# A change to a kernel

A Trainium2 kernel in raw Bass. Each change is traced through the code before it is run; then its result is given, and at the end why.

## The inputs

From the reference program:

~~~python
kernel_name = 'mk_decoder_preln_d1_seqx_r8_4a897d'
~~~

The reference program's inputs, by name, type and shape:

~~~text
x: float32 [32, 64, 512]
ctx_4096: float32 [32, 64, 512]
mask_1x1xSxS2_ff0: float32 [1, 1, 64, 64]
L0_attn_wq: float32 [512, 512]
L0_attn_wk: float32 [512, 128]
L0_attn_wv: float32 [512, 128]
L0_attn_wo: float32 [512, 512]
L0_xattn_Wq: float32 [4096, 512]
L0_xattn_Wk: float32 [1024, 512]
L0_xattn_Wv: float32 [1024, 512]
L0_xattn_Wo: float32 [512, 4096]
L0_xattn_q_norm_w: float32 [128]
L0_xattn_k_norm_w: float32 [128]
L0_ffn_gate_w: float32 [512, 8]
L0_ffn_up_w: float32 [512, 1024]
L0_ffn_down_w: float32 [1024, 512]
L0_ffn_fc1_w: float32 [512, 256]
L0_ffn_fc2_w: float32 [256, 512]
L0_ffn_expert_w: float32 [256, 256]
L0_ffn_ln_gamma: float32 [512]
L0_ffn_ln_beta: float32 [512]
~~~

## The kernel

This version passes the check below. Parts that the changes do not touch are left out, as marked.

~~~python
from contextlib import ExitStack
import numpy as np
import concourse.bass as bass
from concourse import mybir
F32 = mybir.dt.float32
FR = mybir.dt.float32r
BF16 = mybir.dt.bfloat16
ALU = mybir.AluOpType
ACT = mybir.ActivationFunctionType
AX_X = mybir.AxisListType.X
P = 128
D = 512
KC = D // P
SEQ = 64
BATCH = 32
HALVES = 2
HALF = BATCH * SEQ // HALVES
NT = HALF // P
NSEQ = HALF // SEQ
NG = 8
REP = 4
# ... lines 22 to 27 left out
COLS = 512
UNITS1 = NSEQ * 2
# ... lines 30 to 36 stand in the diff
URING = 6
SRING = 3
W_KV, W_Q, W_O, W_OT = 0, 1024, 3072, 5120
W_H = 4096
PIECES = [(W_KV, 512), (W_KV + 512, 512), (W_Q, 1024), (W_Q + 1024, 1024), (W_O, 1024), (W_O + 1024, 1024)]
# ... lines 42 to 52 stand in the diff
           "*ln6 *ln7 *ctx6 *ctx7 " + SELF_END)
LAST = FFN + " latt3 up30 up31 up32 up33"
def numbered(names, first):
    return {name.strip("*"): first + n for n, name in enumerate(names.split())
            if name[0] == "*" or name in SELF_END.split()}
def ffn_numbered(names):
# ... lines 59 to 64 stand in the diff
    def __init__(self, sem, n0, n1, n2, n3, by=1):
        self.sem, self.n0, self.n1, self.n2, self.n3, self.by = sem, n0, n1, n2, n3, by
class Place:
    def __init__(self, stage, half, turn=None):
        self.stage, self.half, self.turn = stage, half, turn
    def at(self, c, k):
        value = c.n0 + k
        if self.stage > 1:
            value += c.n1
        if self.stage > 2:
            value += NG * c.n2
        value = self.half * (c.by * (c.n1 + NG * c.n2 + c.n3)) + c.by * value
        if self.stage == 2 and c.n2:
            value = self.turn * (c.by * c.n2) + value
        return value
    def piece(self, n):
        first = self.half * N_PIECES + (0, 6, 6 + 6 * NG)[self.stage - 1] + n
        return first, (self.turn * 6 + first if self.stage == 2 else first)
    def slot(self, n):
        return self.piece(n)[0] % SRING
    def landed(self, n):
        loads = 16 * (self.piece(n)[0] // SRING + 1)
        return self.turn * (16 * 6 // SRING) + loads if self.stage == 2 else loads
def decoder_block(nc, x_in, ctx_in, mask_in, w_self, w_cross, qn_in, kn_in, w_ffn,
                  f1g_in, expt_in, fc2_in, gamma_in, beta_in, out):
    with ExitStack() as stack:
        def sb(name, shape, dt=F32):
            return stack.enter_context(nc.sbuf_tensor(name, shape, dt))
        def bank(name):
            return stack.enter_context(nc.psum_tensor(name, [P, COLS], F32))
        credited = []
        def count(name, n0, n1, n2, n3, by=1):
            c = Count(stack.enter_context(nc.semaphore(name)), n0, n1, n2, n3, by)
            if n0:
                credited.append(c)
            return c
        x = sb("x", [P, NT, D])
        xn_hi, xn_lo = sb("xn_hi", [P, KC, HALF], FR), sb("xn_lo", [P, KC, HALF], FR)
        cx_hi, cx_lo = sb("cx_hi", [P, KC, HALF], FR), sb("cx_lo", [P, KC, HALF], FR)
        dn_hi = cx_hi[:].rearrange("p k t -> p (k t)")
        dn_lo = cx_lo[:].rearrange("p k t -> p (k t)")
        w_hi, w_lo = sb("w_hi", [P, 6144], FR), sb("w_lo", [P, 6144], FR)
# ... lines 107 to 115 stand in the diff
        w23_hi, w23_lo = sb("w23_hi", [P, 2, D], FR), sb("w23_lo", [P, 2, D], FR)
        f1g_hi, f1g_lo = sb("f1g_hi", [P, KC, LAT + NE], FR), sb("f1g_lo", [P, KC, LAT + NE], FR)
# ... lines 118 to 128 stand in the diff
        gsel = sb("gsel", [P, NG])
        mhalf = sb("mhalf", [P, 16])
        bn = sb("bn", [P, NT, 6])
# ... lines 132 to 137 left out
        q1t = qb[:].rearrange("p (b l r q) -> p b l r q", l=2, r=REP, q=SEQ // 2)
# ... lines 139 to 156 left out
        ht_lo = w_lo[:, W_H:W_H + 2048].rearrange("p (f t) -> p f t", f=INNER // P)
        acc = [bank("acc0"), bank("acc1")]
# ... lines 159 to 167 stand in the diff
        gaps_clear = count("gaps_clear", 0, 1, 0, 0)
        const_ld, const_made, wqk_made, w23_rdy, w23_hi_done, w23_lo_done, f1g_hi_done, f1g_lo_done = (
            count(n, 0, 0, 0, 0) for n in ("const_ld", "const_made", "wqk_made", "w23_rdy", "w23_hi_done",
# ... lines 171 to 177 left out
        w_lo_done = stack.enter_context(nc.semaphore("w_lo_done"))
        zone_clear = count("zone_clear", 0, 0, 0, 0)
        acc_rdy = count("acc_rdy", 1, ACC1, TURN, ACC3)
        acc_free = [count(f"acc_free{i}", 1, ACC1 // 2, TURN // 2, ACC3 // 2) for i in range(2)]
        ctx_hi_done = count("ctx_hi_done", 0, NT, 0, 0)
        ln_bn, ln_aggr, ln_veps, ln_rstd, ln_xn, ln_hi_done = (
            count(n, 0, 2 * NT, 0, NT) for n in ("ln_bn", "ln_aggr", "ln_veps", "ln_rstd", "ln_xn", "ln_hi_done"))
        q_sum = count("q_sum", 2, 0, NT, 0)
        k_sum = count("k_sum", 2, 0, CHUNKS, 0)
# ... lines 187 to 193 stand in the diff
        sc_rdy, s_add, s_max, s_sub, s_exp, s_sum, s_rec, s_nrm, pt_rdy, pt_done = (
            count(n, 1, UNITS1, CHUNKS, 0) for n in ("sc_rdy", "s_add", "s_max", "s_sub", "s_exp", "s_sum",
                                                     "s_rec", "s_nrm", "pt_rdy", "pt_done"))
        ot_hi_done = count("ot_hi_done", 0, NT, CHUNKS, 0)
        ot_lo_done = count("ot_lo_done", 2, NT, CHUNKS, 0)
        ot_hi_half, ot_lo_half = (count(n, 0, 0, 0, CHUNKS - 1) for n in ("ot_hi_half", "ot_lo_half"))
        y_rdy = count("y_rdy", 1, NT, NT, NT)
        y_free = count("y_free", 2, NT, NT, NT)
        hsq_done, ht_hi_done, ht_lo_done = (
            count(n, 0, 0, 0, 4 * CHUNKS) for n in ("hsq_done", "ht_hi_done", "ht_lo_done"))
        latt_hi_done = count("latt_hi_done", 0, 0, 0, CHUNKS)
        top_done, route_done, y_bn, y_aggr, y_ve, y_rs, xb_done, x_out = (
            count(n, 0, 0, 0, NT) for n in ("top_done", "route_done", "y_bn", "y_aggr", "y_ve", "y_rs",
# ... lines 207 to 219 stand in the diff
                return (w_hi, w_lo)[part][:, at:at + width], width
            if n in (3, 4, 5, 7):
# ... lines 222 to 225 left out
        def evacuated(eng, at, n):
            eng.wait_ge(acc_free[n % 2].sem, at(acc_free[n % 2], n // 2 + 1))
        def tile_of(a, i):
            return a[:, :, i * P:(i + 1) * P]
        def carry_wait_dve():
            nc.vector.memset(scrap[:, 0:1], 0.0)
        def blocks(columns):
            return columns[:].rearrange("p (k t) -> p k t", k=4)
        def by_sequence(columns):
            return columns.rearrange("p (b h q) -> p b h q", b=2, h=REP)
        def by_head(columns):
            return columns.rearrange("p (h b q) -> p b h q", b=2, h=REP)
        def spread(small, count_, width):
# ... lines 239 to 246 stand in the diff
        def _(sp):
            def load_constants():
                sp.dma_start(qrow, qn_in.rearrange("d o -> o d").to_broadcast([P, HD2])).then_inc(const_ld.sem, 16)
# ... lines 250 to 258 left out
                sp.dma_start(beta[:], beta_in.to_broadcast([P, D])).then_inc(const_ld.sem, 16)
            def load_piece(place, source, n):
                first, number = place.piece(n)
                if first >= SRING:
                    sp.wait_ge(w_lo_done, number - SRING + 1)
                width = source.shape[-1]
                sp.dma_start(stage[:, place.slot(n), 0:width], source).then_inc(w_ld[place.slot(n)], 16)
# ... lines 266 to 334 left out
        def _(pe):
# ... lines 336 to 342 left out
            def pieces_split(place, last):
                pe.wait_ge(w_hi_done, place.piece(last)[1] + 1)
                pe.wait_ge(w_lo_done, place.piece(last)[1] + 1)
            def transpose_tile(at, n, source):
                to = acc_bank(at, n)
                for k in range(4):
                    ins = nc.tensor.transpose(to[:, k * P:(k + 1) * P], source[:, k * P:(k + 1) * P], ident[:])
                ins.then_inc(acc_rdy.sem, 1)
# ... lines 351 to 353 left out
            def project_kv(at, n, m, a_hi, a_lo):
                to = acc_bank(at, n)
                for t in range(2):
                    i = 2 * m + t
                    for k in range(KC):
                        w = slice(W_KV + k * 256, W_KV + (k + 1) * 256)
                        ins = split_mm(to[:, t * 256:(t + 1) * 256],
                                       a_hi[:, k, i * P:(i + 1) * P], a_lo[:, k, i * P:(i + 1) * P],
# ... lines 362 to 376 stand in the diff
                    pe.wait_ge(ot_hi_done.sem, at(ot_hi_done, made))
                    pe.wait_ge(ot_lo_done.sem, at(ot_lo_done, made))
                    pe.wait_ge(y_free.sem, at(y_free, free))
                hi, lo = (blocks(o[:, i % 2, :]) for o in (ot_hi, ot_lo))
                w = slice(W_O + h * D, W_O + (h + 1) * D)
                ins = split_mm(to[:], hi[:, h], lo[:, h], w_hi[:, w], w_lo[:, w], h == 0, h == REP - 1)
                if h == REP - 1:
                    ins.then_inc(y_rdy.sem, 1)
            def project_out(at, i, made):
                for h in range(REP):
                    project_part(at, i, made, h, y[i % 2], i - 1)
# ... lines 388 to 398 left out
            def project_chunk_q(place, k):
                if k % CHUNKS == 0:
                    pieces_split(place, 6 * (k // CHUNKS) + 3)
                for t in range(2):
                    i = 2 * (k % CHUNKS) + t
                    to = acc_bank(*use(place, k, C_Q + t))
# ... lines 405 to 416 left out
            def self_kv(half, m):
                at = Place(1, half).at
                to = proj_bank(half, f"kv{m}")
# ... lines 420 to 429 left out
                ins.then_inc(proj_rdy.sem, 1)
            def self_query_part(half, n, k):
                at = Place(1, half).at
                s, r = n // REP, n % REP
                if n == 0 and k % 2 == 0:
                    pieces_split(Place(1, half), 2 + k // 2)
                if r == 0 and k == 0:
                    for i in range(4 * s, 4 * s + 4):
                        evacuated(pe, at, A1[half][f"ln{i}"])
# ... lines 439 to 444 stand in the diff
                w = slice(W_Q + k * D + r * P, W_Q + k * D + (r + 1) * P)
                ins = split_mm(to[:], w_hi[:, w], w_lo[:, w],
# ... lines 447 to 453 stand in the diff
            def transpose_ctx(half, i):
# ... lines 455 to 496 left out
            def self_attention(half):
                place = Place(1, half)
                at = place.at
                def transpose_keys(m):
                    pe.wait_ge(proj_out.sem, at(proj_out, PROJ[half][f"kv{2 * m + 1}"] + 1))
                    to = acc_bank(at, A1[half][f"kt{m}"])
                    for k in range(4):
                        ins = nc.tensor.transpose(to[:, k * P:(k + 1) * P], kv[:, 4 * m + k, 0:P], ident[:])
                    ins.then_inc(acc_rdy.sem, 1)
# ... lines 506 to 508 left out
                    pe.wait_ge(w23_lo_done.sem, 2)
# ... lines 510 to 533 stand in the diff
                        to = ot1[32 * k:32 * (k + 1)].rearrange("p (b r l q) -> p b l r q", b=2, r=REP, l=2)
                        ins = nc.tensor.matmul(to[:, b % 2, l], vbd[:, b % 4, k, :],
                                               probt[:, u % 2, k * P:(k + 1) * P], start=True, stop=True)
# ... lines 537 to 540 left out
                self_queries(half, 5)
# ... lines 542 to 590 stand in the diff
                pe.wait_ge(qt_done.sem, at(qt_done, k + 1))
                pe.wait_ge(sib_done.sem, at(sib_done, k + 1))
                pe.wait_ge(s_add.sem, at(s_add, k))
                pe.wait_ge(ot_lo_done.sem, at(ot_lo_done, max(k - 1, 0) if after is None else after))
                for t in range(2):
                    for j in range(4):
                        for i in range(4):
                            rows = slice(32 * i, 32 * (i + 1))
# ... lines 599 to 604 left out
                ins.then_inc(sc_rdy.sem, 1)
            def transpose_probs2(at, k, tile):
                pe.wait_ge(s_nrm.sem, at(s_nrm, k + 1))
                pe.wait_ge(y_free.sem, at(y_free, tile + 1))
                for n in range(4):
                    ins = nc.tensor.transpose(y[0][:, n * P:(n + 1) * P], prob[:, k % PRING, n * P:(n + 1) * P],
                                              ident[:])
                ins.then_inc(pt_rdy.sem, 1)
            def values2(place, k, scored):
# ... lines 614 to 617 left out
                for t in range(2):
                    for b in range(2):
                        rows = slice(b * SEQ, (b + 1) * SEQ)
# ... lines 621 to 640 left out
            def last_turn_and_ffn(half):
# ... lines 642 to 644 left out
                def up(q, m):
# ... lines 646 to 650 left out
                    to = acc_bank(at, A3[half][f"up{q}{m}"])
# ... lines 652 to 657 left out
                def latent(q):
                    for t in range(2):
                        to = acc_bank(at, A3[half][f"lat{q}{t}"])
# ... lines 661 to 666 left out
                def transpose_latent(q):
                    for t in range(2):
                        evacuated(pe, at, A3[half][f"lat{q}{t}"])
                    to = acc_bank(at, A3[half][f"latt{q}"])
# ... lines 671 to 760 left out
        def _(act):
            def split_piece(place, n):
                act.wait_ge(w_ld[place.slot(n)], place.landed(n))
                target, width = piece_target(place.stage, n, 0)
                nc.scalar.copy(target, stage[:, place.slot(n), 0:width]).then_inc(w_hi_done, 1)
            def transposed_hi(at, n, target, done):
                act.wait_ge(acc_rdy.sem, at(acc_rdy, n + 1))
                nc.scalar.copy(target, blocks(acc[n % 2])).then_inc(done.sem, 1)
            def exps(at, u, buffer):
                act.wait_ge(s_sub.sem, at(s_sub, u + 1))
                nc.scalar.activation(prob[:, buffer, :], prob[:, buffer, :], ACT.Exp).then_inc(s_exp.sem, 1)
            def unit_exps(at, u):
                act.wait_ge(s_sub.sem, at(s_sub, u + 1))
                pr = seen(u, u % URING)
# ... lines 775 to 781 stand in the diff
                at, n = use(place, k, C_KV)
                act.wait_ge(acc_rdy.sem, at(acc_rdy, n + 1))
# ... lines 784 to 787 left out
                nc.scalar.activation(ksq[:, k % 2], whole[:, :, 0:P], ACT.Square).then_inc(acc_free[n % 2].sem, 1)
            def queries(place, k, t):
                at, n = use(place, k, C_Q + t)
                act.wait_ge(acc_rdy.sem, at(acc_rdy, n + 1))
# ... lines 792 to 795 left out
                nc.scalar.activation(qsq[:, t], blocks(acc[n % 2]), ACT.Square).then_inc(acc_free[n % 2].sem, 1)
# ... lines 797 to 800 left out
            def self_kv(half, m):
                at, n = Place(1, half).at, PROJ[half][f"kv{m}"]
                act.wait_ge(proj_rdy.sem, at(proj_rdy, n + 1))
                nc.scalar.copy(kv[:, 2 * m:2 * m + 2, :], quad[:, n % 4].rearrange("p (t c) -> p t c", t=2)
                               ).then_inc(proj_out.sem, 1)
            def self_queries(half, q):
                at = Place(1, half).at
                s, r = q // REP, q % REP
                if s == 0:
# ... lines 810 to 815 stand in the diff
                    source, done = acc[n % 2][:], acc_free[n % 2]
                nc.scalar.mul(q1t[:, s * 8:(s + 1) * 8, :, r, :],
                              source.rearrange("p (b l q) -> p b l q", b=8, l=2), HD1 ** -0.5).then_inc(done.sem, 1)
# ... lines 819 to 853 left out
            def second_projections():
# ... lines 855 to 861 left out
                act.wait_ge(x_out.sem, Place(3, 0).at(x_out, NT))
# ... lines 863 to 875 left out
                self_kv(1, 3)
# ... lines 877 to 887 stand in the diff
                        act.wait_ge(proj_out.sem, at(proj_out, PROJ[half]["kv3"] + 1))
                    if b >= 4:
                        act.wait_ge(pv_done.sem, at(pv_done, 2 * b - 6))
                    rows = slice((b % 2) * SEQ, (b % 2 + 1) * SEQ)
                    values = kv[rows, b // 2, P:2 * P].rearrange("p (i g d) -> p g i d", i=4, g=2)
                    for g2 in range(2):
# ... lines 894 to 947 stand in the diff
                sibling_keys(first.at, 0)
                queries(first, 1, 1)
# ... lines 950 to 963 left out
            def evacuate_probs2(at, k):
                act.wait_ge(pt_rdy.sem, at(pt_rdy, k + 1))
                nc.scalar.copy(probt[:, k % 2, :], y[0][:]).then_inc(pt_done.sem, 1)
# ... lines 967 to 1094 left out
        def _(dve):
            def rest(target, whole, high):
                return nc.vector.tensor_tensor(target, whole, high.bitcast(F32), ALU.subtract)
# ... lines 1098 to 1141 left out
            def row_max(at, u, buffer):
                dve.wait_ge(s_add.sem, at(s_add, u + 1))
                nc.vector.tensor_reduce(pmax[:, buffer, :], prob[:, buffer, :].rearrange("p (g k) -> p g k", g=8),
                                        AX_X, ALU.max).then_inc(s_max.sem, 1)
            def sums(at, u, buffer):
                dve.wait_ge(s_exp.sem, at(s_exp, u + 1))
                nc.vector.tensor_reduce(psum_[:, buffer, :], prob[:, buffer, :].rearrange("p (g k) -> p g k", g=8),
                                        AX_X, ALU.add).then_inc(s_sum.sem, 1)
                dve.wait_ge(s_sum.sem, at(s_sum, u + 1))
                nc.vector.reciprocal(prec[:, buffer, :], psum_[:, buffer, :]).then_inc(s_rec.sem, 1)
            def output_lo(at, i):
                dve.wait_ge(ot_hi_done.sem, at(ot_hi_done, i + 1))
                rest(by_head(ot_lo[:, i % 2, :]), by_sequence(ot1), by_head(ot_hi[:, i % 2, :])
                     ).then_inc(ot_lo_done.sem, 1)
            def update_x(at, i):
                dve.wait_ge(y_rdy.sem, at(y_rdy, i + 1))
                nc.vector.tensor_tensor(x[:, i % NT, :], y[i % 2][:], x[:, i % NT, :], ALU.add).then_inc(y_free.sem, 1)
            def constants():
                dve.wait_ge(const_ld.sem, 16 * N_CONST)
# ... lines 1161 to 1168 stand in the diff
                    dve.wait_ge(w23_hi_done.sem, l + 1)
                    rest(w23_lo[:, l, :], y[l][:], w23_hi[:, l, :]).then_inc(w23_lo_done.sem, 1)
# ... lines 1171 to 1226 left out
            def key_squares(place, k):
                before, n = use(place, k, C_KV)
                evacuated(dve, before, n)
                nc.vector.tensor_reduce(qkss[:, k % 2, 2 * REP:], ksq[:, k % 2], AX_X, ALU.add).then_inc(k_sum.sem, 1)
            def query_squares(place, k, t):
                before, n = use(place, k, C_Q + t)
# ... lines 1233 to 1240 left out
            def scale_chunk(at, k):
                dve.wait_ge(qk_rs.sem, at(qk_rs, k + 1))
                c = k % CHUNKS
                for t in range(2):
                    keys = kv[:, 2 * c + t, 0:P]
# ... lines 1246 to 1248 left out
                q = qraw[:, t:t + 2].rearrange("p t h d -> p (t h) d")
                nc.vector.tensor_tensor(q, q, spread(qkrs[:, k % 2, 0:2 * REP], 2 * REP, HD2), ALU.mult
# ... lines 1251 to 1265 stand in the diff
                                            ).then_inc(s_max.sem, 1)
                def unit_sums(u):
                    dve.wait_ge(s_exp.sem, at(s_exp, u + 1))
                    nc.vector.tensor_reduce(psum_[:, u % URING, :], seen(u, u % URING), AX_X, ALU.add
                                            ).then_inc(s_sum.sem, 1)
                    dve.wait_ge(s_sum.sem, at(s_sum, u + 1))
# ... lines 1272 to 1324 stand in the diff
                key_squares(first, 1)
                query_squares(first, 1, 0)
# ... lines 1327 to 1344 left out
            def weights_lo(place, n):
                dve.wait_ge(w_lo_done, place.piece(n)[1])
                dve.wait_ge(w_hi_done, place.piece(n)[1] + 1)
                high, width = piece_target(place.stage, n, 0)
                low, _ = piece_target(place.stage, n, 1)
                rest(low, stage[:, place.slot(n), 0:width], high).then_inc(w_lo_done, 1)
# ... lines 1351 to 1555 left out
        def _(pool):
            def split_piece(place, n):
                pool.wait_ge(w_hi_done, place.piece(n)[1] + 1)
                high, width = piece_target(place.stage, n, 0)
                low, _ = piece_target(place.stage, n, 1)
                nc.gpsimd.tensor_tensor(low, stage[:, place.slot(n), 0:width], high.bitcast(F32), ALU.subtract
# ... lines 1562 to 1567 stand in the diff
                c = slice(strip * 256, (strip + 1) * 256)
                ins = nc.gpsimd.tensor_tensor(low[:, c], stage[:, place.slot(n), c], high[:, c].bitcast(F32),
                                              ALU.subtract)
                if (strip + 1) * 256 == width:
                    ins.then_inc(w_lo_done, 1)
            def rsqrt(target, source, width):
                return nc.gpsimd.tensor_tensor(target, source, mhalf[:, 0:width], ALU.pow)
            def layernorm_rstd(at, first, i):
                pool.wait_ge(ln_veps.sem, at(ln_veps, first + i + 1))
                rsqrt(rstd[:, i:i + 1], veps[:, i:i + 1], 1).then_inc(ln_rstd.sem, 1)
# ... lines 1578 to 1582 left out
            def normalise_probs(at, u, buffer):
                pool.wait_ge(s_rec.sem, at(s_rec, u + 1))
                pr = prob[:, buffer, :].rearrange("p (g k) -> p g k", g=8)
                nc.gpsimd.tensor_tensor(pr, pr, spread(prec[:, buffer, :], 8, SEQ), ALU.mult).then_inc(s_nrm.sem, 1)
            def unit_subtract_max(at, u):
                pool.wait_ge(s_max.sem, at(s_max, u + 1))
                pr = seen(u, u % URING)
                nc.gpsimd.tensor_tensor(pr, pr, spread(pmax[:, u % URING, :], 8, pr.shape[-1]), ALU.subtract
                                        ).then_inc(s_sub.sem, 1)
            def unit_normalise(at, u):
                pool.wait_ge(s_rec.sem, at(s_rec, u + 1))
                pr = seen(u, u % URING)
                nc.gpsimd.tensor_tensor(pr, pr, spread(prec[:, u % URING, :], 8, pr.shape[-1]), ALU.mult
                                        ).then_inc(s_nrm.sem, 1)
# ... lines 1597 to 1634 left out
            def norm_rsqrt(at, k):
                pool.wait_ge(qk_ve.sem, at(qk_ve, k + 1))
                rsqrt(qkrs[:, k % 2, :], qkve[:, k % 2, :], 2 * REP + 2).then_inc(qk_rs.sem, 1)
            def self_attention(half):
# ... lines 1639 to 1649 left out
                pool.wait_ge(acc_rdy.sem, at(acc_rdy, A1[half]["ctx7"] + 1))
                nc.gpsimd.memset(prob[:, 0:URING, :].rearrange("p (r two) (g k) -> p two r g k", two=2, g=8)[:, 0, :, :, 32:],
                                 0.0).then_inc(gaps_clear.sem, 1)
                for p in range(-AHEAD, NSEQ):
# ... lines 1654 to 1673 stand in the diff
                norm_rsqrt(first.at, 1)
                layernorm_rstd(at, NT, 7)
# ... lines 1676 to 1678 left out
            def slot(place, k, next_group=True):
                at = place.at
                if k == 0:
                    pool.wait_ge(w_lo_done, place.piece(4)[1])
# ... lines 1683 to 1808 left out
~~~

## The check

Each version is built for the chip and then run in the instruction-level simulator with its race detector on. The run must end, and the outputs must be finite and agree with the reference within bounds. A version can fail by a data race, a semaphore race, a deadlock, NaN or inf, wrong values, a read of memory that it has not written, or a refusal by the build. The simulator fills memory that was never written with NaN and refuses most reads of bytes that still belong to an earlier tile.

## Change 1, to the kernel above

~~~diff
--- before.py
+++ after.py
@@ -30,7 +30,7 @@
 CHUNKS = NT // 2
 USES = 3
 TURN = USES * CHUNKS
-ACC1 = 3 * NT + 6
+ACC1 = 2 * NT + 4
 ACC3 = NT + 7 * CHUNKS
 AHEAD = 2
 PRING = 4
@@ -42,11 +42,9 @@
 N_PIECES = 6 + 6 * NG + 8
 N_CONST = 14
 C_KV, C_Q = 0, 1
-EARLY = {name: n for n, name in enumerate(
-    ["lx5", "lx6", (1, C_KV), (1, C_Q), (1, C_Q + 1), (2, C_KV), (2, C_Q), (2, C_Q + 1), "lx7"])}
 FFN = ("ln0 ln1 lat00 lat01 up00 ln2 ln3 up01 latt0 ln4 up02 ln5 up03 lat10 lat11 ln6 ln7 latt1 "
        "up10 up11 up12 up13 lat20 lat21 latt2 up20 up21 up22 up23 lat30 lat31")
-SELF_END = "kt0 q4 kt1 q5 q6 q7 lx0 lx1 lx2 lx3 lx4 ckv cq0 cq1"
+SELF_END = "kt0 q4 kt1 q5"
 FIRST = ("*ln0 *ln1 *ln2 *ln3 *ln4 *ln5 *ctx0 *ctx1 *ln6 *ln7 "
          "*ctx2 *ctx3 *ctx4 *ctx5 *ctx6 *ctx7 " + SELF_END)
 BETWEEN = (FFN + " *ln0 *ln1 latt3 up30 up31 up32 up33 *ln2 *ln3 *ln4 *ln5 *ctx0 *ctx1 *ctx2 *ctx3 *ctx4 *ctx5 "
@@ -59,6 +57,7 @@
     return {name: n for n, name in enumerate(names.split()) if name[0] != "*" and name not in SELF_END.split()}
 PROJ = [{name: n for n, name in enumerate(names.split())}
         for names in ("kv0 kv1 q0 q1 kv2 q2 kv3 q3", "kv0 kv1 q0 kv2 q1 q2 q3 kv3")]
+SOLO = {name: n for n, name in enumerate("q6 q7 lx0 lx1 lx2 lx3 lx4 lx5 lx6 lx7".split())}
 A1 = [numbered(FIRST, 0), numbered(BETWEEN, -ACC3)]
 A3 = [ffn_numbered(BETWEEN), ffn_numbered(LAST)]
 class Count:
@@ -107,9 +106,9 @@
         stage = sb("stage", [P, SRING, 1024])
         qb = sb("qb", [P, 4096])
         kv = sb("kv", [P, NT, 2 * P])
-        kt = sb("kt", [P, HALF])
+        kk = sb("kk", [P, 2, HALF])
+        kt, kspace = kk[:, 0], kk[:, 1]
         vbd = sb("vbd", [P, 4, 4, 32])
-        kspace = sb("kspace", [P, 1024])
         prob = sb("prob", [P, URING, COLS])
         probt = sb("probt", [P, 2, COLS])
         xn = sb("xn", [P, 2, D])
@@ -118,11 +117,11 @@
         beta = sb("beta", [P, D])
         latt_hi, latt_lo = sb("latt_hi", [P, 2, 2 * P], FR), sb("latt_lo", [P, 2, 2 * P], FR)
         scrap = sb("scrap", [P, 2])
-        kbd = kspace[:].rearrange("p (r g k) -> p r g k", r=2, g=NG)
-        qsq = kspace[:].rearrange("p (t h d) -> p t h d", t=2, h=REP)
+        qsq = kspace.rearrange("p (t h d) -> p t h d", t=2, h=REP)
         ksq = sb("ksq", [P, 2, 2, P])
         ident = sb("ident", [P, P])
-        ident_b, causal_b = sb("ident_b", [P, P], BF16), sb("causal_b", [P, NG, SEQ // 2], BF16)
+        query_b, causal_b = sb("query_b", [P, REP, SEQ // 2], BF16), sb("causal_b", [P, 2, SEQ // 2], BF16)
+        query_f, parity = sb("query_f", [P, SEQ // 2]), sb("parity", [P, 2])
         causal = sb("causal", [P, SEQ // 2])
         mask = sb("mask", [P, 2, SEQ])
         wrow = sb("wrow", [P, HD2])
@@ -159,9 +158,9 @@
         quad = stack.enter_context(nc.psum_tensor("quad", [P, 4, COLS], F32))
         ot = quad[:, 2:4]
         y = [bank("y0"), bank("y1")]
-        sc = [quad[:, 0, 0:256].rearrange("p (g k) -> p g k", g=NG), quad[:, 1].rearrange("p (g k) -> p g k", g=NG)]
-        pt = [quad[:, 3], y[1]]
-        ot1 = quad[:, 2]
+        near = quad[:, :, 0:SEQ].rearrange("p i (g k) -> p i g k", g=2)
+        far = quad[:, :, SEQ:3 * SEQ].rearrange("p i (g k) -> p i g k", g=2)
+        pt1, ot1, solo = acc[0][:], acc[1][:], y[1][:]
         both_ot = ot.rearrange("p b (n q) -> p b n q", q=SEQ)
         const_step = count("const_step", 0, 0, 0, 0)
         causal_made = count("causal_made", 0, 0, 0, 0)
@@ -187,7 +186,8 @@
         qk_ve, qk_rs, qk_nrm = (count(n, 0, 0, CHUNKS, 0) for n in ("qk_ve", "qk_rs", "qk_nrm"))
         proj_rdy, proj_out = (count(n, 0, 8, 0, 0) for n in ("proj_rdy", "proj_out"))
         kt_done, sib_done, qt_done = (count(n, 0, 0, CHUNKS, 0) for n in ("kt_done", "sib_done", "qt_done"))
-        kbd_done = count("kbd_done", 0, NSEQ, 0, 0)
+        solo_rdy, solo_free = (count(n, 0, len(SOLO), 0, 0) for n in ("solo_rdy", "solo_free"))
+        parity_made = count("parity_made", 0, 0, 0, 0)
         vbd_done = count("vbd_done", 0, NSEQ, 0, 0)
         pv_done = count("pv_done", 0, UNITS1, 0, 0)
         ot_rdy = count("ot_rdy", 0, 0, CHUNKS, 0)
@@ -207,13 +207,7 @@
                                             "xb_done", "x_out"))
         block = stack.enter_context(nc.Block())
         def use(place, k, j):
-            if k == 0 and j < 3:
-                return Place(1, place.half).at, A1[place.half][("ckv", "cq0", "cq1")[j]]
-            return place.at, EARLY.get((k, j), USES * k + j)
-        def lx(half, i):
-            if i < NT - 3:
-                return Place(1, half).at, A1[half][f"lx{i}"]
-            return Place(2, half, 0).at, EARLY[f"lx{i}"]
+            return place.at, USES * k + j
         def piece_target(stage_no, n, part):
             if stage_no < 3:
                 at, width = PIECES[n % 6]
@@ -239,8 +233,6 @@
             return small.unsqueeze(2).to_broadcast([P, count_, width])
         def seen(u, buffer):
             return prob[:, buffer, :].rearrange("p (g k) -> p g k", g=8)[:, :, 0:32 if u % 2 == 0 else SEQ]
-        def self_y(i):
-            return y[1 if i == NT - 1 else 0]
         def own_block(r, g2):
             return vbd[g2 * SEQ:(g2 + 1) * SEQ, r, :, g2 * HD1:(g2 + 1) * HD1]
         @block.sync
@@ -362,15 +354,10 @@
                                        w_hi[:, w], w_lo[:, w], k == 0, k == KC - 1)
                 ins.then_inc(acc_rdy.sem, 1)
             def transpose_probs(at, u, buffer):
-                if u == 0:
-                    pe.wait_ge(y_free.sem, at(y_free, 0))
-                    pe.wait_ge(ot_lo_done.sem, at(ot_lo_done, 0))
-                    pe.wait_ge(gaps_clear.sem, at(gaps_clear, 1))
                 pe.wait_ge(s_nrm.sem, at(s_nrm, u + 1))
-                pe.wait_ge(pt_done.sem, at(pt_done, max(u - 1, 0)))
-                to = pt[u % 2]
+                pe.wait_ge(pt_done.sem, at(pt_done, u))
                 for k in range(4):
-                    ins = nc.tensor.transpose(to[:, k * P:(k + 1) * P], prob[:, buffer, k * P:(k + 1) * P], ident[:])
+                    ins = nc.tensor.transpose(pt1[:, k * P:(k + 1) * P], prob[:, buffer, k * P:(k + 1) * P], ident[:])
                 ins.then_inc(pt_rdy.sem, 1)
             def project_part(at, i, made, h, to, free):
                 if h == 0:
@@ -439,6 +426,10 @@
                 if s == 0:
                     number = PROJ[half][f"q{n}"]
                     to = proj_bank(half, f"q{n}") if k == 0 else quad[:, number % 4]
+                elif n >= 6:
+                    to = solo
+                    if k == 0:
+                        pe.wait_ge(solo_free.sem, at(solo_free, SOLO[f"q{n}"]))
                 else:
                     number = A1[half][f"q{n}"]
                     to = acc_bank(at, number) if k == 0 else acc[number % 2]
@@ -447,7 +438,7 @@
                                xn_hi[:, k, s * COLS:(s + 1) * COLS], xn_lo[:, k, s * COLS:(s + 1) * COLS],
                                k == 0, k == KC - 1)
                 if k == KC - 1:
-                    ins.then_inc((acc_rdy if s else proj_rdy).sem, 1)
+                    ins.then_inc((proj_rdy if s == 0 else acc_rdy if n < 6 else solo_rdy).sem, 1)
             def self_queries(half, n):
                 for k in range(KC):
                     self_query_part(half, n, k)
@@ -510,24 +501,32 @@
                 def scores1(b):
                     if b == 0:
                         pe.wait_ge(proj_out.sem, at(proj_out, 8))
+                        evacuated(pe, at, A1[half]["kt0"])
                     if b == NSEQ // 2:
-                        for n in range(REP, 2 * REP):
+                        evacuated(pe, at, A1[half]["kt1"])
+                        for n in (4, 5):
                             evacuated(pe, at, A1[half][f"q{n}"])
-                    pe.wait_ge(kbd_done.sem, at(kbd_done, b + 1))
-                    near, far = (slice(l * SEQ // 2, (l + 1) * SEQ // 2) for l in range(2))
-                    queries = [q1t[:, b, l].rearrange("p r q -> p (r q)") for l in range(2)]
-                    pe.wait_ge(s_add.sem, at(s_add, max(2 * b - 1, 0)))
-                    nc.tensor.matmul(sc[0], queries[0], kbd[:, b % 2, :, near], start=True, stop=False)
-                    nc.tensor.matmul(sc[0], ident_b[:], causal_b[:], start=False, stop=True).then_inc(sc_rdy.sem, 1)
+                        pe.wait_ge(solo_free.sem, at(solo_free, 2))
                     pe.wait_ge(s_add.sem, at(s_add, 2 * b))
-                    nc.tensor.matmul(sc[1], queries[1], kbd[:, b % 2], start=True, stop=False)
-                    nc.tensor.matmul(sc[1][:, :, far], ident_b[:], causal_b[:], start=False, stop=True
-                                     ).then_inc(sc_rdy.sem, 1)
+                    for l, scores in enumerate((near, far)):
+                        keys = slice(b * SEQ, b * SEQ + (l + 1) * SEQ // 2)
+                        for i in range(4):
+                            rows = slice(32 * i, 32 * (i + 1))
+                            nc.tensor.matmul(scores[:, i], q1t[rows, b, l].rearrange("p r q -> p (r q)"),
+                                             kk[rows, :, keys], start=True, stop=False)
+                        for i in range(4):
+                            rows = slice(32 * i, 32 * (i + 1))
+                            ins = nc.tensor.matmul(scores[:, i, :, l * SEQ // 2:],
+                                                   query_b[rows].rearrange("p r q -> p (r q)"), causal_b[rows],
+                                                   start=False, stop=True)
+                        ins.then_inc(sc_rdy.sem, 1)
                 def values1(u):
                     b, l = u // 2, u % 2
                     i = b // 2
                     pe.wait_ge(pt_done.sem, at(pt_done, u + 1))
                     pe.wait_ge(vbd_done.sem, at(vbd_done, b + 1))
+                    if u == 0:
+                        evacuated(pe, at, A1[half]["q5"])
                     if u % 4 == 0:
                         pe.wait_ge(ot_lo_done.sem, at(ot_lo_done, i))
                     for k in range(4):
@@ -542,49 +541,74 @@
                 scores1(1)
                 def second_norm(i):
                     pe.wait_ge(ln_xn.sem, at(ln_xn, NT + i + 1))
-                    transpose_tile(*lx(half, i), xn[:, i % 2, :])
-                def query_parts(p):
-                    for k in (2 * p, 2 * p + 1):
-                        self_query_part(half, 6 + k // 4, k % 4)
+                    pe.wait_ge(solo_free.sem, at(solo_free, SOLO[f"lx{i}"]))
+                    for k in range(4):
+                        ins = nc.tensor.transpose(solo[:, k * P:(k + 1) * P], xn[:, i % 2, k * P:(k + 1) * P], ident[:])
+                    ins.then_inc(solo_rdy.sem, 1)
+                def normed(i):
+                    pe.wait_ge(solo_free.sem, at(solo_free, SOLO[f"lx{i}"] + 1))
+                def behind(p, second):
+                    if p == 0:
+                        for k in ((2,) if second else (0, 1)):
+                            self_query_part(half, 6, k)
+                    elif p == 1:
+                        if not second:
+                            self_query_part(half, 6, 3)
+                    elif p < 4:
+                        self_query_part(half, 7, 2 * (p - 2) + second)
+                    else:
+                        if p == 4 and not second:
+                            pieces_split(place, 5)
+                        i = (p - 4) // 2
+                        project_part(at, i, i + 1, 2 * (p % 2) + second, y[0], i)
+                pe.wait_ge(y_free.sem, at(y_free, 0))
+                pe.wait_ge(gaps_clear.sem, at(gaps_clear, 1))
                 for p in range(NSEQ + 1):
                     if p + AHEAD < NSEQ:
                         scores1(p + AHEAD)
-                    if p == 0:
-                        query_parts(0)
                     if p >= 1:
                         values1(2 * p - 2)
                         values1(2 * p - 1)
+                    if p == 0:
+                        behind(0, 0)
+                        evacuated(pe, at, A1[half]["kt1"])
                     if p < NSEQ:
                         transpose_probs(at, 2 * p, (2 * p) % URING)
+                    if p > 0:
+                        behind(p, 0)
+                    else:
+                        behind(0, 1)
+                    if p < NSEQ:
                         transpose_probs(at, 2 * p + 1, (2 * p + 1) % URING)
-                    if 0 < p < 4:
-                        query_parts(p)
-                    if p == 4:
-                        pieces_split(place, 5)
-                    if p >= 4:
-                        i = (p - 4) // 2
-                        for h in (2 * (p % 2), 2 * (p % 2) + 1):
-                            project_part(at, i, i + 1, h, self_y(i), i)
-                    if p >= 8 and p % 2 == 0:
-                        second_norm((p - 8) // 2)
+                    if p > 0:
+                        behind(p, 1)
+                    if p >= 9 and p % 2 == 1:
+                        second_norm((p - 9) // 2)
                 for h in (2, 3):
-                    project_part(at, 6, 7, h, self_y(6), 6)
+                    project_part(at, 6, 7, h, y[0], 6)
+                second_norm(4)
                 first = Place(2, half, 0)
                 project_chunk_kv(first, 0)
+                second_norm(5)
+                pe.wait_ge(ot_lo_done.sem, at(ot_lo_done, NT))
+                normed(1)
                 project_chunk_q(first, 0)
-                second_norm(5)
                 second_norm(6)
                 project_chunk_kv(first, 1)
+                normed(3)
                 project_chunk_q(first, 1)
-                project_out(at, NT - 1, NT)
+                for h in range(REP):
+                    project_part(at, 7, NT, h, y[0], 7)
                 scores2(first, 0)
                 project_chunk_kv(first, 2)
+                normed(5)
                 project_chunk_q(first, 2)
                 second_norm(7)
                 scores2(first, 1)
-                transpose_probs2(first.at, 0, -2)
+                transpose_probs2(first.at, 0, -1)
                 project_chunk_kv(first, 3)
                 values2(first, 0, 2)
+                normed(7)
                 project_chunk_q(first, 3)
             def scores2(place, k, after=None):
                 at = place.at
@@ -775,7 +799,7 @@
                 nc.scalar.activation(pr, pr, ACT.Exp).then_inc(s_exp.sem, 1)
             def evacuate_probs(at, u, buffer):
                 act.wait_ge(pt_rdy.sem, at(pt_rdy, u + 1))
-                nc.scalar.copy(probt[:, buffer, :], pt[buffer][:]).then_inc(pt_done.sem, 1)
+                nc.scalar.copy(probt[:, buffer, :], pt1).then_inc(pt_done.sem, 1)
             def output_hi(i):
                 nc.scalar.copy(by_head(ot_hi[:, i % 2, :]), by_sequence(ot1)).then_inc(ot_hi_done.sem, 1)
             def keys_and_values(place, k):
@@ -810,6 +834,9 @@
                     n = PROJ[half][f"q{q}"]
                     act.wait_ge(proj_rdy.sem, at(proj_rdy, n + 1))
                     source, done = quad[:, n % 4], proj_out
+                elif q >= 6:
+                    act.wait_ge(solo_rdy.sem, at(solo_rdy, SOLO[f"q{q}"] + 1))
+                    source, done = solo, solo_free
                 else:
                     n = A1[half][f"q{q}"]
                     act.wait_ge(acc_rdy.sem, at(acc_rdy, n + 1))
@@ -877,11 +904,6 @@
             def self_attention(half):
                 place = Place(1, half)
                 at = place.at
-                def keys_out(m):
-                    n = A1[half][f"kt{m}"]
-                    act.wait_ge(acc_rdy.sem, at(acc_rdy, n + 1))
-                    nc.scalar.copy(kt[:, m * COLS:(m + 1) * COLS], acc[n % 2][:]).then_inc(acc_free[n % 2].sem, 1)
-                keys_out(0)
                 def spread_values(b):
                     if b == 0:
                         act.wait_ge(zone_clear.sem, 1)
@@ -894,54 +916,56 @@
                         ins = nc.scalar.copy(own_block(b % 4, g2), values[:, g2])
                     ins.then_inc(vbd_done.sem, 1)
                 def copy_scores(u):
-                    act.wait_ge(sc_rdy.sem, at(sc_rdy, u + 1))
-                    nc.scalar.copy(seen(u, u % URING), sc[u % 2]).then_inc(s_add.sem, 1)
+                    act.wait_ge(sc_rdy.sem, at(sc_rdy, u // 2 * 2 + 2))
+                    target = seen(u, u % URING).rearrange("p (i g) k -> p i g k", i=4)
+                    nc.scalar.copy(target, far if u % 2 else near).then_inc(s_add.sem, 1)
                 spread_values(0)
                 spread_values(1)
                 if half == 0:
                     act.wait_ge(wqk_made.sem, 1)
                     act.wait_ge(f1g_lo_done.sem, 1)
                 self_queries(half, 4)
-                keys_out(1)
                 def second_norm_hi(i):
-                    n_at, n = lx(half, i)
-                    transposed_hi(n_at, n, tile_of(xn_hi, i), ln_hi_done)
+                    act.wait_ge(solo_rdy.sem, at(solo_rdy, SOLO[f"lx{i}"] + 1))
+                    nc.scalar.copy(tile_of(xn_hi, i), blocks(solo)).then_inc(ln_hi_done.sem, 1)
                 for p in range(-AHEAD, NSEQ + 1):
                     scored = p + AHEAD < NSEQ
                     if p == -1:
                         self_queries(half, 5)
                     if scored:
                         copy_scores(2 * (p + AHEAD))
-                    if 0 <= p + 1 < NSEQ:
-                        unit_exps(at, 2 * (p + 1) + 1)
+                        copy_scores(2 * (p + AHEAD) + 1)
+                    if 0 <= p < NSEQ:
+                        evacuate_probs(at, 2 * p, 0)
                     if scored:
-                        copy_scores(2 * (p + AHEAD) + 1)
                         unit_exps(at, 2 * (p + AHEAD))
                     if p >= 2 and p % 2 == 0:
                         i = (p - 2) // 2
                         act.wait_ge(pv_done.sem, at(pv_done, 4 * i + 4))
                         output_hi(i)
                     if 0 <= p < NSEQ:
-                        evacuate_probs(at, 2 * p, 0)
                         evacuate_probs(at, 2 * p + 1, 1)
+                    if scored:
+                        unit_exps(at, 2 * (p + AHEAD) + 1)
                     if p in (1, 3):
                         self_queries(half, 6 + p // 2)
-                    if p >= 8 and p % 2 == 0:
-                        second_norm_hi((p - 8) // 2)
+                    if p >= 9 and p % 2 == 1:
+                        second_norm_hi((p - 9) // 2)
                     if 0 <= p < NSEQ - 2:
                         spread_values(p + 2)
-                    if p in (1, 3, 5, 9):
-                        n = (1, 3, 5, 9).index(p)
+                    if p in (0, 2, 4, 7):
+                        n = (0, 2, 4, 7).index(p)
                         if n > 1:
-                            act.wait_ge(acc_rdy.sem, at(acc_rdy, A1[half]["q7"] + 1))
+                            act.wait_ge(solo_rdy.sem, at(solo_rdy, 2))
                         else:
                             act.wait_ge(proj_rdy.sem, at(proj_rdy, 8))
                         split_piece(Place(2, half, 0), n)
                 first = Place(2, half, 0)
+                second_norm_hi(4)
                 keys_and_values(first, 0)
+                second_norm_hi(5)
                 queries(first, 0, 0)
                 queries(first, 0, 1)
-                second_norm_hi(5)
                 second_norm_hi(6)
                 keys_and_values(first, 1)
                 queries(first, 1, 0)
@@ -1161,8 +1185,13 @@
                 dve.wait_ge(const_made.sem, 2)
                 nc.vector.scalar_tensor_tensor(wrow[:], wrow[:], HD2 ** -0.5, qrow, ALU.mult, ALU.mult
                                                ).then_inc(wqk_made.sem, 1)
-                nc.vector.tensor_copy(ident_b[:], ident[:])
-                nc.vector.tensor_copy(causal_b[:], causal[:].unsqueeze(1).to_broadcast([P, NG, SEQ // 2])
+                nc.vector.tensor_reduce(query_f[:], ident[:].rearrange("p (r q) -> p q r", r=REP), AX_X, ALU.add
+                                        ).then_inc(parity_made.sem, 1)
+                nc.vector.tensor_reduce(parity[:], gsel[:].rearrange("p (i g) -> p g i", g=2), AX_X, ALU.add
+                                        ).then_inc(parity_made.sem, 1)
+                dve.wait_ge(parity_made.sem, 2)
+                nc.vector.tensor_copy(query_b[:], query_f[:].unsqueeze(1).to_broadcast([P, REP, SEQ // 2]))
+                nc.vector.tensor_copy(causal_b[:], causal[:].unsqueeze(1).to_broadcast([P, 2, SEQ // 2])
                                       ).then_inc(causal_made.sem, 1)
             def experts_lo():
                 for l in range(2):
@@ -1251,15 +1280,15 @@
                                         ).then_inc(qk_nrm.sem, 1)
             def self_attention(half):
                 at = Place(1, half).at
-                def spread_keys(b):
-                    if b % (NSEQ // 2) == 0:
-                        evacuated(dve, at, A1[half][f"kt{2 * b // NSEQ}"])
-                    if b >= 2:
-                        dve.wait_ge(sc_rdy.sem, at(sc_rdy, 2 * b - 2))
-                    nc.vector.tensor_tensor(kbd[:, b % 2], kt[:, b * SEQ:(b + 1) * SEQ].unsqueeze(1).to_broadcast(
-                        [P, NG, SEQ]), spread(gsel[:], NG, SEQ), ALU.mult).then_inc(kbd_done.sem, 1)
-                spread_keys(0)
-                spread_keys(1)
+                def keys_out(m):
+                    n = A1[half][f"kt{m}"]
+                    dve.wait_ge(acc_rdy.sem, at(acc_rdy, n + 1))
+                    for g in range(2):
+                        ins = nc.vector.tensor_scalar(kk[:, g, m * COLS:(m + 1) * COLS], acc[n % 2][:],
+                                                      parity[:, g:g + 1], None, ALU.mult)
+                    ins.then_inc(acc_free[n % 2].sem, 1)
+                keys_out(0)
+                keys_out(1)
                 def unit_max(u):
                     dve.wait_ge(s_add.sem, at(s_add, u + 1))
                     nc.vector.tensor_reduce(pmax[:, u % URING, :], seen(u, u % URING), AX_X, ALU.max
@@ -1272,53 +1301,53 @@
                     nc.vector.reciprocal(prec[:, u % URING, :], psum_[:, u % URING, :]).then_inc(s_rec.sem, 1)
                 def updated(i):
                     dve.wait_ge(y_rdy.sem, at(y_rdy, i + 1))
-                    nc.vector.tensor_tensor(x[:, i, :], self_y(i)[:], x[:, i, :], ALU.add).then_inc(y_free.sem, 1)
+                    nc.vector.tensor_tensor(x[:, i, :], y[0][:], x[:, i, :], ALU.add).then_inc(y_free.sem, 1)
                 def second_statistics(i):
                     dve.wait_ge(y_free.sem, at(y_free, i + 1))
                     statistics(at, NT, i)
                 def second_norm(i):
                     dve.wait_ge(ln_rstd.sem, at(ln_rstd, NT + i + 1))
                     if i >= 2:
-                        before, n = lx(half, i - 2)
-                        dve.wait_ge(acc_rdy.sem, before(acc_rdy, n + 1))
+                        dve.wait_ge(solo_rdy.sem, at(solo_rdy, SOLO[f"lx{i - 2}"] + 1))
                     nc.vector.tensor_scalar(xn[:, i % 2, :], x[:, i, :], mv[:, i, 0:1], rstd[:, i:i + 1],
                                             ALU.subtract, ALU.mult).then_inc(ln_xn.sem, 1)
                 def second_norm_lo(i):
-                    before, n = lx(half, i)
                     dve.wait_ge(ln_hi_done.sem, at(ln_hi_done, NT + i + 1))
-                    rest(tile_of(xn_lo, i), blocks(acc[n % 2]), tile_of(xn_hi, i)).then_inc(acc_free[n % 2].sem, 1)
+                    rest(tile_of(xn_lo, i), blocks(solo), tile_of(xn_hi, i)).then_inc(solo_free.sem, 1)
+                first = Place(2, half, 0)
                 for p in range(-AHEAD, NSEQ + 1):
                     scored = p + AHEAD < NSEQ
-                    if 2 <= p + 3 < NSEQ:
-                        spread_keys(p + 3)
+                    if scored:
+                        unit_max(2 * (p + AHEAD))
+                        unit_max(2 * (p + AHEAD) + 1)
                     if p >= 6 and p % 2 == 0:
                         updated((p - 6) // 2)
-                    if p >= 9 and p % 2 == 1:
-                        second_norm_lo((p - 9) // 2)
+                    if p >= 11 and p % 2 == 1:
+                        second_norm_lo((p - 11) // 2)
                     if scored:
-                        unit_max(2 * (p + AHEAD))
-                    if 0 <= p + 1 < NSEQ:
-                        unit_sums(2 * (p + 1) + 1)
-                    if scored:
-                        unit_max(2 * (p + AHEAD) + 1)
                         unit_sums(2 * (p + AHEAD))
                     if p >= 2 and p % 2 == 0:
                         output_lo(at, (p - 2) // 2)
-                    if p >= 6 and p % 2 == 0:
-                        second_statistics((p - 6) // 2)
+                    if scored:
+                        unit_sums(2 * (p + AHEAD) + 1)
                     if p >= 7 and p % 2 == 1:
-                        second_norm((p - 7) // 2)
-                first = Place(2, half, 0)
+                        second_statistics((p - 7) // 2)
+                    if p >= 8 and p % 2 == 0:
+                        second_norm((p - 8) // 2)
+                    if p in (1, 3):
+                        weights_lo(first, p // 2)
+                second_norm_lo(3)
+                second_statistics(5)
                 second_norm_lo(4)
                 second_norm(5)
                 updated(6)
                 second_statistics(6)
                 key_squares(first, 0)
+                second_norm_lo(5)
                 second_norm(6)
                 query_squares(first, 0, 0)
                 query_squares(first, 0, 1)
                 variance(first.at, 0)
-                second_norm_lo(5)
                 second_norm_lo(6)
                 scale_chunk(first.at, 0)
                 transposed(first, 0)
@@ -1562,6 +1591,7 @@
                                         ).then_inc(w_lo_done, 1)
             def split_strip(place, n, strip):
                 if strip == 0:
+                    pool.wait_ge(w_lo_done, place.piece(n)[1])
                     pool.wait_ge(w_hi_done, place.piece(n)[1] + 1)
                 high, width = piece_target(place.stage, n, 0)
                 low, _ = piece_target(place.stage, n, 1)
@@ -1654,20 +1684,15 @@
                     scored = p + AHEAD < NSEQ
                     if scored:
                         unit_subtract_max(at, 2 * (p + AHEAD))
-                    if p >= 7 and p % 2 == 1:
-                        layernorm_rstd(at, NT, (p - 7) // 2)
-                    if 0 <= p + 1 < NSEQ:
-                        unit_normalise(at, 2 * (p + 1) + 1)
+                        unit_subtract_max(at, 2 * (p + AHEAD) + 1)
+                    if p >= 8 and p % 2 == 0:
+                        layernorm_rstd(at, NT, (p - 8) // 2)
                     if scored:
-                        unit_subtract_max(at, 2 * (p + AHEAD) + 1)
                         unit_normalise(at, 2 * (p + AHEAD))
-                    if 2 <= p < 14:
-                        strip = p - 2
-                        if strip < 4:
-                            split_strip(Place(2, half, 0), strip // 2, strip % 2)
-                        else:
-                            split_strip(Place(2, half, 0), 1 + strip // 4, strip % 4)
-                for i in (5, 6):
+                        unit_normalise(at, 2 * (p + AHEAD) + 1)
+                    if 5 <= p < 13:
+                        split_strip(Place(2, half, 0), 2 + (p - 5) // 4, (p - 5) % 4)
+                for i in (4, 5, 6):
                     layernorm_rstd(at, NT, i)
                 first = Place(2, half, 0)
                 norm_rsqrt(first.at, 0)
~~~

### Trace

1. Hunks in order.
- `ACC1` 30 → 20; `EARLY` removed; `SELF_END` cut to four names; `SOLO` added with ten uses.
- `kt` and `kspace` become halves of `kk`; `kbd` is removed; `query_b`, `query_f`, `parity` are new; `causal_b` shrinks to [P, 2, 32].
- `near` and `far` are views over all four `quad` banks; `pt1 = acc[0]`, `ot1 = acc[1]`, `solo = y[1]`.
- Semaphores `solo_rdy`, `solo_free`, `parity_made` replace `kbd_done`; `use` is simplified.
- PE: `transpose_probs` uses one bank, q6 and q7 go to `solo`, `scores1` uses four row tiles, the loop is reordered.
- ACT: `keys_out` is removed, `copy_scores` waits for both units, the loop is reordered.
- DVE: new constants, `keys_out`, `weights_lo(first, p // 2)`.
- Pool: a new `w_lo_done` wait; strips only for pieces 2 and 3.

2. Counts. `FIRST` has 16 starred names plus 4 = 20 = `ACC1`. kt0=16, q4=17, kt1=18, q5=19, so the keys land in acc[0] and the queries in acc[1]. `solo_rdy` gets 2 + 8 increments; `solo_free` gets 2 from ACT and 8 from `second_norm_lo` (p=11,13,15 give 0,1,2; the tail prints 3 to 6; number 7 lies in omitted lines). Stage 2 now counts all 12 uses as `USES * k + j`, equal to `TURN`. The counts agree.

3. Operands of `scores1`. Row tile i writes `quad` bank i, so no two row tiles share a bank, as the Trainium skill page "TensorE: Matmul & The Clock Gate" lays out for small K. Stationary `q1t[rows, b, l]` is [32, 128]; moving `kk[rows, :, keys]` is [32, 2, 32] or [32, 2, 64], matching `near[:, i]` and `far[:, i]`. Both operands start at partition 32i. In one bank `near` closes with `stop=True` before `far` starts; the second start clears bits only, and columns 0:64 keep their data. The mask matmul adds onto columns just written. `query_f[p, q]` is 1 where p % 32 == q, so each row tile selects `causal[32i + q]`; the contents of `causal` and `gsel` are set in omitted lines.

4. `quad` between PE and ACT. `copy_scores(u)` waits `sc_rdy` for `u // 2 * 2 + 2`, so both units are written first. `scores1(b)` waits `at(s_add, 2 * b)`; with credit 1 that is 2b copies, so b=1 waits for copies 0 and 1, and b=15 for copy 29. At b=0 `proj_out` 8 frees the projection banks. Only ACT reads, and the banks are free before each write.

5. `pt1` and `ot1`. Before the first transpose PE runs `evacuated(kt1)`; `pt_done` at u means u evacuations. `values1(0)` waits `evacuated(q5)`. The `ot_lo_done` wait at i, with credit 2, is the unchanged `at(ot_lo_done, i)`. `at` adds n0 to k, so the value n0 + i is i real increments beyond the credit: tile i−1 is drained. In the tail `project_chunk_kv(first, 0)` takes use 0, acc[0], after `values1(31)` waited `pt_done` 32. Use 1, acc[1], follows `pe.wait_ge(ot_lo_done.sem, at(ot_lo_done, NT))`. Both aliases are ordered.

6. Removed waits of `transpose_probs`. `y_free` 0 and `gaps_clear` 1 move before the loop, ahead of q6's first write to y[1] and the first transpose. `ot_lo_done` 0 stays in `values1(0)`. None is lost.

7. `kk`. DVE `keys_out` writes both halves and increments `acc_free` on its second instruction; PE waits `evacuated(kt0)` at b=0 and `evacuated(kt1)` at b=8. `qsq` overlays `kk[:, 1]`; ACT writes it in the tail, after `copy_scores(31)` waited `sc_rdy` 32. Is the write to `kk[:, 1]` in half 1 ordered after the last `qsq` use of half 0? DVE waits `acc_rdy` for kt0, which follows every stage-2 use on the acc chain; the old `kbd` overlay had the same position. `parity` is written before `dve.wait_ge(parity_made.sem, 2)`.

8. `solo` chain. q6 waits `solo_free` 0, q7 waits 1 at p=2 (ACT frees at p=1). `scores1(8)` at p=6 waits 2 (ACT p=3). `second_norm(i)` at PE p=9+2i waits 2+i, so lx1 at p=11 needs DVE `second_norm_lo(0)` at p=11. Before it DVE runs `unit_max(26)`, needing `scores1(13)`, issued at the head of PE p=11, and ACT `copy_scores(26)` at the head of ACT p=11, whose p=10 work needs only PE p=10. No cycle forms. The tail: `second_norm(4)` needs `second_norm_lo(3)`, first in the DVE tail; `second_norm(5)` needs DVE `second_norm_lo(4)` and `second_norm(5)`, with pool rstd 4 and 5 fed by statistics at p=15 and the tail. ACT reads `solo` before DVE through `ln_hi_done`.

9. `y[0]`. `behind(p)` for p=4…16 with i=(p−4)//2 does h 0,1 on even p and 2,3 on odd p; p=16 gives i=6, h 0,1, and the tail h 2,3. At p=6, i=1 needs `y_free` 1, from `updated(0)` at DVE p=6, which needs `y_rdy` from p=5. `transpose_probs2(first.at, 0, -1)` waits `at(y_free, 0)` in stage 2, all 8 updates, correct now that tile 7 sits in y[0].

10. Softmax loop for cycles. PE p=0 needs `s_nrm` 1: pool p=−2 does subtract 0,1 then normalise; ACT p=−2 copies and exps; DVE sums follow. ACT p evacuates unit 2p after copying `scores1(p+2)`; PE issues that first, then `values1` for p−1, needing ACT p−1. `output_hi` needs `values1(2p−1)`, issued before transpose 2p+1. `prob` buffer reuse: the copy of 2p+4 overwrites unit 2p−2, evacuated at ACT p−1 after `pt_rdy`. `probt[0]` at evacuate 2p follows `values1(2p−2)` through in-order matmuls and `pt_rdy`. The loop advances.

11. Weights. ACT splits piece 0 at p=0, 1 at p=2, 2 at p=4, 3 at p=7. DVE makes low 0 at p=1 and low 1 at p=3; pool does piece 2 at p=5…8 and piece 3 at p=9…12. `w_lo_done` has two producers: DVE waits for the piece number first, and so does pool with its new line, so increments are chained. Piece 0 of stage 2 is number 6, so DVE p=1 needs stage-1 piece 5 low done; that pool code is omitted. Pieces 2 and 3 overwrite W_Q: hi waits `solo_rdy` 2 (q7 done at PE p=3), low follows `w_hi_done`. Piece 3 loads after low 0. Widths 1024 give four strips each.

12. `xn` data. `second_norm_hi(0)` overwrites `xn_hi` at p=9, after q7. `project_chunk_q(first, 0)` reads tiles 0,1 after `normed(1)`; later chunks after `normed(3)`, `(5)`, `(7)`. `normed(7)` needs `second_norm_lo(7)` in omitted DVE lines; the old `lx` helper is gone and the local functions cover it. Does `solo` clash with stage-2 use of y[1]? The first `project_out` comes after `normed(7)`.

13. Weighing. No printed line gives a certain fault. The riskiest new access is the reuse of acc[1] as `ot1` and then for stage-2 queries, closed by `pe.wait_ge(ot_lo_done.sem, at(ot_lo_done, NT))`; next is `quad`, closed by `at(s_add, 2 * b)`. Remaining risks are a race or cycle through the omitted tail lines and a build refusal of the row tile at partition 96. The forecast is a pass.

Verdict before the run: it passes the check (chance of passing: 62 in 100).

### Result

The version passed the check. It also gave the right result on a Trainium2 chip.

## Why change 1 passed

A near version failed with a data race:

~~~text
PsumBankConflict: PSUM bank conflict (core 0): Activation READ(quad) and the earlier PE WRITE(quad) both use PSUM bank 2, partitions 0-31, and nothing orders them: the earlier instruction is PE instruction #245 and engine Activation is only synchronized with PE instructions through #240.
Prior Instruction I-669 :  PE Matmult out=[dt.float32@quad_set+96:[[2048, 128], [64, 2], [1, 32]]] in=[dt.bfloat16@causal_b_set:[[64, 32], [1, 64]], dt.bfloat16@query_b_set:[[128, 32], [1, 128]]] start_tensor_calc=False stop_tensor_calc=True tile_size=(32, 128) tile_position=(0, 0) 
[cut]
~~~

From that version to this one:

~~~diff
--- before.py
+++ after.py
@@ -917,5 +917,5 @@
                     ins.then_inc(vbd_done.sem, 1)
                 def copy_scores(u):
-                    act.wait_ge(sc_rdy.sem, at(sc_rdy, u + 1))
+                    act.wait_ge(sc_rdy.sem, at(sc_rdy, u // 2 * 2 + 2))
                     target = seen(u, u % URING).rearrange("p (i g) k -> p i g k", i=4)
                     nc.scalar.copy(target, far if u % 2 else near).then_inc(s_add.sem, 1)
~~~

The tight spot is ACT's read of the scores in `quad`. After the change `near` (columns 0:64) and `far` (columns 64:192) lie in the same four banks, on all partitions. The Trainium skill page "PSUM — Partial Sum Buffer" states the deciding rule: two engines on one bank and quadrant at once collide, even on disjoint columns.

`act.wait_ge(sc_rdy.sem, at(sc_rdy, u // 2 * 2 + 2))` holds both copies of sequence b until `far` is finished. `at(s_add, 2 * b)` holds the next `scores1` until both copies are done.

The near version waits `u + 1`, so for even u ACT reads `near` while PE still writes `far`. I-669 writes `quad_set+96`, which is 64 + 32: the `query_b` by `causal_b` mask matmul into `far`, at `tile_position=(0, 0)`, row tile 0. The gap from #240 to #245 fits the last `near` matmul, four `far` score matmuls, then this one. The message cuts the read off, but only the wait in `copy_scores` differs, and for odd u the two waits are equal, so the read is `copy_scores` for an even u. Before the change `u + 1` was safe because `sc[0]` and `sc[1]` sat in separate banks, `quad[:, 0]` and `quad[:, 1]`. The near version on a chip: not run.

The trace in hindsight. Step 4 decided it, quoting the `u // 2 * 2 + 2` wait, though it did not say that the shared bank is what requires it; step 13 named `at(s_add, 2 * b)` for `quad` instead.

Step 8 is false in "needs only PE p=10": ACT's p=10 also runs `unit_exps` for 24 and 25, which wait `s_sub` from pool, behind DVE's `unit_max`. No cycle follows.

Steps 2, 3, 7, 11 and 12 rested partly on left-out lines. The pass shows no race or cycle there in the simulator; the build and the chip run settle the row tile at partition 96.

To carry over. When a change moves two PSUM outputs from separate banks into different columns of one bank, check that the reader of the first waits for the last matmul into that bank and quadrant, not only for its own columns, or that PE waits for that read before it writes the second.
